# A change to a kernel

A Trainium2 kernel in raw Bass. Each change is traced through the code before it is run; then its result is given, and at the end why.

## The inputs

From the reference program:

~~~python
kernel_name = 'mk_xattn_ffn_d1_seqx_r4_268c5f'
~~~

The reference program's inputs, by name, type and shape:

~~~text
x: float32 [2, 1024, 256]
ctx_1024: float32 [2, 77, 256]
mask_BxSxS2_bk1: bool [2, 1024, 77]
L0_xattn_Wq: float32 [256, 1024]
L0_xattn_Wk: float32 [256, 1024]
L0_xattn_Wv: float32 [256, 1024]
L0_xattn_Wo: float32 [1024, 256]
L0_xattn_bo: float32 [256]
L0_ffn_w1: float32 [8, 704, 256]
L0_ffn_w2: float32 [8, 256, 704]
L0_ffn_w3: float32 [8, 704, 256]
L0_ffn_new_w1: float32 [1, 704, 256]
L0_ffn_new_w2: float32 [1, 256, 704]
L0_ffn_new_w3: float32 [1, 704, 256]
L0_ffn_gate_weight: float32 [8, 256]
L0_ffn_new_gate_weight: float32 [1, 256]
L0_ffn_gate_bias: float32 [1]
~~~

## The kernel

This version passes the check below. Parts that the changes do not touch are left out, as marked.

~~~python
# ... lines 1 to 4 stand in the diff
F32, F16, BF16 = mybir.dt.float32, mybir.dt.float16, mybir.dt.bfloat16
I32, U32, U8 = mybir.dt.int32, mybir.dt.uint32, mybir.dt.uint8
ALU = mybir.AluOpType
ACT = mybir.ActivationFunctionType
AX = mybir.AxisListType
P = 128
B, N, D = 2, 1024, 256
T = B * N
J = 77
HEADS, DH = 16, 64
INNER = HEADS * DH
HJ = HEADS * J
HJP = 1280
NCH = HJP // P
PAIRS = HEADS // 2
PJ = 2 * J
KD = D // P
E9 = 9
HID = 704
HC = 6
HB = 2 * HID // P
HCUT = HID // P * P
NT = T // P
# ... lines 28 to 31 left out
WC = W13C + HC * D
EARLY = 7
SLOTS = 3
# ... lines 35 to 38 left out
QC = WC // 4
SC_H = [6, 6, 4]
LN_EPS = 1e-5
SP_P, SP_B, SP_W = 1024.0, 64.0, 64.0
MASKED = -3.0e38
Z_ONE = 16.635532
C_ID, C_TRI, C_IOTA, C_LT, C_TOK, C_P = 0, 128, 256, 384, 465, 481
C_ALL = 483
def at_least(eng, sem, n):
    if n > 0:
        eng.wait_ge(sem, n)
def build(nc, x, ctxT, mask, wq, wk, wv, wo, bo, wt, gate, gbias, consts, out):
    with ExitStack() as ctx:
        def sb(name, shape, dt):
            return ctx.enter_context(nc.sbuf_tensor(name, shape, dt))
        def sem(name):
            return ctx.enter_context(nc.semaphore(name))
        def sems(name, n):
            return [sem(f"{name}{k}") for k in range(n)]
# ... lines 58 to 61 left out
        idb = sb("idb", [P, P], BF16)
        trib = sb("trib", [P, P], BF16)
        onesb = sb("onesb", [P, P], BF16)
        iota16 = sb("iota16", [P, P], F16)
        bo_b = sb("bo_b", [P, D], F32)
        gb_b = sb("gb_b", [P, E9], F32)
# ... lines 68 to 73 stand in the diff
        idx_all = sb("idx_all", [P, NF], U32)
        cw_all = sb("cw_all", [P, NF], F32)
        eid = sb("eid", [P, NF], I32)
        stage = sb("stage", [P, SLOTS, QC], F32)
        WORK = 37328
        work = sb("work", [P, WORK], mybir.dt.uint8)
        ps = ctx.enter_context(nc.psum_tensor("ps", [P, 8, 512], F32))
        def view(base, off, shape, dt):
            n = int(np.prod(shape)) * mybir.dt.size(dt)
            v = base[:, off:off + n].bitcast(dt)
            names = "abcd"[:len(shape)]
            if len(shape) > 1:
                v = v.rearrange(f"p ({' '.join(names)}) -> p {' '.join(names)}", **dict(zip(names[1:], shape[1:])))
            return v, off + n
# ... lines 88 to 97 left out
        a_hi, o = lview(o, [KD, B, HJ], F16)
        a_lo, o = lview(o, [KD, B, HJ], F16)
# ... lines 100 to 104 left out
        b_hi, o = lview(o, [B, NCH, D], F16)
# ... lines 106 to 109 left out
        assert o <= v1_end, (o, v1_end)
        o = 0
        ebuf1, o = view(work, o, [HJP], F32)
# ... lines 113 to 119 stand in the diff
        x1b, o = view(work, o, [2, D], F32)
        xn2b, o = view(work, o, [2, D], F32)
        xn2t, o = view(work, o, [KD, P], F32)
        ROUTE = o
        xbuf, o = view(work, o, [2, D], F32)
        xnb, o = view(work, o, [2, D], F32)
# ... lines 126 to 162 left out
        def pview(off, shape, dt):
            n = int(np.prod(shape)) * mybir.dt.size(dt)
            v = pro[:, off // 2:(off + n) // 2].bitcast(dt)
            names = "abcd"[:len(shape)]
            if len(shape) > 1:
                v = v.rearrange(f"p ({' '.join(names)}) -> p {' '.join(names)}", **dict(zip(names[1:], shape[1:])))
            return v, off + n
        o = 0
        wq_sb, o = pview(o, [INNER // P, D], F32)
        wk_sb, o = pview(o, [KD, INNER], F32)
        wv_sb, o = pview(o, [KD, INNER], F32)
# ... lines 174 to 180 stand in the diff
        held = con[:, C_TRI + 4 * NT + 12:C_TRI + 4 * NT + 12 + NF].bitcast(I32)
        assert 4 * NT + 12 + NF <= P
        x_all = w_all[:, 0:NT * D * 2].bitcast(F32).rearrange("p (i d) -> p i d", d=D)
        R = {}
# ... lines 185 to 193 left out
        ]:
            if name == "sel":
                assert o <= ROUTE_MID, (o, ROUTE_MID)
            if name == "slot":
                R["ecmp"], _ = view(work, o, [NF2, E9], F32)
            if name == "u1":
                R["ueq2"], o2 = view(work, o, [2, NT, NF2], F16)
# ... lines 201 to 208 stand in the diff
        stats1, stat1_ok, rstd1 = sem("stats1"), sem("stat1_ok"), sem("rstd1")
        vz_ok, kv_mm, k_ok = (sem(n) for n in ("vz_ok", "kv_mm", "k_ok"))
        v_half = sems("v_half", 2)
        a_mm, a_hi_ok, a_lo_ok = sem("a_mm"), sem("a_hi_ok"), sem("a_lo_ok")
        b_mm, b_hi_ok, b_lo_ok = sem("b_mm"), sem("b_hi_ok"), sem("b_lo_ok")
        w_in = sems("w_in", SLOTS)
        w_sc_ok, w_hi_ok, w_lo_ok = sem("w_sc_ok"), sem("w_hi_ok"), sem("w_lo_ok")
        x_in, xr_in = sems("x_in", 2), sems("xr_in", 2)
        x1_out, xn2_out, xn2_late = sems("x1_out", 2), sems("xn2_out", 2), sems("xn2_late", 2)
        xn_ok, xt_mm, xh_ok, xl_ok, sc_mm = (sem(n) for n in ("xn_ok", "xt_mm", "xh_ok", "xl_ok", "sc_mm"))
        max_ok, sub_ok, exp_ok, sum_ok, rec_ok, norm_ok = (sem(n) for n in (
# ... lines 220 to 223 left out
        rt = sem("rt")
        cut_ok, max8_ok = sem("cut_ok"), sem("max8_ok")
        x0_mm, x0h_ok, x0l_ok = sem("x0_mm"), sem("x0h_ok"), sem("x0l_ok")
        s16_ok, rank_mm, top_ok, sig_ok, v1_ok, u1_ok, v2_ok, map_mm, idx_ok, eid_ok, tab_ok, held_ok = (sem(n) for n in (
            "s16_ok", "rank_mm", "top_ok", "sig_ok", "v1_ok", "u1_ok", "v2_ok", "map_mm", "idx_ok", "eid_ok", "tab_ok", "held_ok"))
        zero_ok, zero_out, clear = sem("zero_ok"), sem("zero_out"), sem("clear")
        g_in, s_out = sems("g_in", 2), sems("s_out", 2)
        fxh_ok, fxl_ok, w13_mm, silu_ok, h_ok = (sem(n) for n in (
            "fxh_ok", "fxl_ok", "w13_mm", "silu_ok", "h_ok"))
        hh_ok, hl_ok, w2_mm, y_ok = (sem(n) for n in ("hh_ok", "hl_ok", "w2_mm", "y_ok"))
# ... lines 234 to 240 stand in the diff
            return 0 <= s - lag < NT
        def cap(n):
            return min(n, NT)
        F_FIRST, F_LAST = -3, NF + 5
        Y_BANKS = (7, 4)
# ... lines 246 to 251 left out
        W_LAST = W_STEP + 2 * EARLY - W_PRE // 2
        def on_w(n):
            return W_STEP <= n < W_LAST
        def w_at(n):
            return W_PRE + 2 * (n - W_STEP)
# ... lines 257 to 263 stand in the diff
            return w_all[:, off:off + QC]
        def stored(eng, i):
            if i < 0:
                return
            if i < K1:
# ... lines 269 to 284 stand in the diff
        def map_of(ph):
            if ph == 0:
                return [ps[:, ID_BANK[0], 0:NF1]] + [ps[:, CW_BANK, v * NF1:(v + 1) * NF1] for v in range(2)]
            return [ps[:, ID_BANK[1], v * NF2:(v + 1) * NF2] for v in range(3)]
        block = ctx.enter_context(nc.Block())
        @block.sync
        def _(sp):
            half = INNER // 2
            sp.dma_start(ctx_sb, ctxT.rearrange("(k p) j -> p k j", p=P)).then_inc(ctx_in, 16)
            for g in range(2):
                sp.dma_start(wk_sb[:, :, g * half:(g + 1) * half],
                             wk[:, g * half:(g + 1) * half].rearrange("(k p) n -> p k n", p=P)).then_inc(wk_in[g], 16)
            x_tiles = x.rearrange("(i p) d -> p i d", p=P)
# ... lines 298 to 303 stand in the diff
                if g == 0:
# ... lines 305 to 316 stand in the diff
            for rows in (slice(T, T + P), slice(T + P, TR)):
                sp.dma_start(acc[rows, :], zero).then_inc(zero_out, 16)
                sp.dma_start(xn2_rows[rows, :], zero).then_inc(zero_out, 16)
# ... lines 320 to 329 stand in the diff
            def load_xr(i):
                at_least(sp, x1_ok, i - 1)
                sp.dma_start(xrb[:, i % 2], xv[i]).then_inc(xr_in[i % 2], 16)
            def store_x1(i):
                sp.wait_ge(x1_ok, i + 1)
                sp.dma_start(acc[i * P:(i + 1) * P, :], x1b[:, i % 2]).then_inc(x1_out[i % 2], 16)
            def store_xn2(i):
                sp.wait_ge(xn2_ok, i + 1)
                landed = xn2_out[i % 2] if i < K1 else xn2_late[i % 2]
                sp.dma_start(xn2_rows[i * P:(i + 1) * P, :], xn2b[:, i % 2]).then_inc(landed, 16)
            def step(n):
                if on(n, -2) and n >= 0:
                    load_x(n + 2)
                if on(n, LAG_X1 + 1):
                    store_x1(n - LAG_X1 - 1)
                if on(n, LAG_G):
                    store_xn2(n - LAG_G)
                if on(n, 1):
                    load_xr(n - 1)
                if n == 1:
                    load_w(W_PRE - 1)
                if W_STEP <= n + 1 < W_LAST:
                    load_w(w_at(n + 1))
                    load_w(w_at(n + 1) + 1)
                if n == W_LAST:
                    load_w(4 * EARLY)
# ... lines 356 to 363 stand in the diff
            store_xn2(NT - 4)
            store_x1(NT - 2)
            store_xn2(NT - 3)
            load_w(4 * EARLY + 3)
            store_x1(NT - 1)
            store_xn2(NT - 2)
            def turn_hidden(t):
                at_least(sp, w2_mm, t - 1)
                sp.wait_ge(hl_ok, t + 1)
                sp.dma_start_transpose(out=ht[:, t % 2], in_=hs[:, t % 2]).then_inc(ht_in[t % 2], 16)
# ... lines 374 to 398 left out
            for k in range(2):
                sp.wait_ge(s_out[k], 16 * (NF // 2))
        @block.tensor
        def _(pe):
            def head_values(w, m, bank):
                for k in range(KD):
# ... lines 405 to 445 stand in the diff
            pe.wait_ge(cpy, 1)
            warm(WARM, WARM_BANK)
            pe.wait_ge(ctx_in, 16)
            for m in range(PAIRS):
# ... lines 450 to 459 stand in the diff
            def scores(i):
                par, b = i % 2, i // TPB
                pe.wait_ge(xl_ok, i + 1)
                h0 = 0
                for c, nh in enumerate(SC_H):
# ... lines 465 to 469 left out
                    for k in range(KD):
                        for lhs, rhs in ((x_h, a_hi_f), (x_l, a_hi_f), (x_h, a_lo_f)):
                            col = b * HJ + k * B * HJ + h0 * J
                            mm = pe.matmul(dst, lhs[:, par, k, :], rhs[:, col:col + w], start=False,
                                           stop=(k == KD - 1 and rhs is a_lo_f))
                    mm.then_inc(sc_mm, 1)
                    h0 += nh
            def prob_turn(i):
                pe.wait_ge(norm_ok, i + 1)
# ... lines 479 to 484 stand in the diff
                    mm.then_inc(pt_mm, 1)
            def project(i):
                b = i // TPB
                at_least(pe, x1_ok, i)
                for c in range(NCH):
                    if c % 4 == 0:
                        pe.wait_ge(pl_ok, 3 * i + c // 4 + 1)
                    for n, (lhs, rhs) in enumerate(((pt_h, b_hi_f), (pt_l, b_hi_f), (pt_h, b_lo_f))):
                        col = b * (NCH * D) + c * D
                        mm = pe.matmul(ps[:, 6, 0:D], lhs[:, c, :], rhs[:, col:col + D],
                                       start=(c == 0 and n == 0), stop=(c == NCH - 1 and n == 2))
                mm.then_inc(out_mm, 1)
            def gate_turn(i):
# ... lines 498 to 501 left out
                for k in range(KD):
                    mm = pe.transpose(ps[:, 7, k * P:(k + 1) * P], xn2b[:, i % 2, k * P:(k + 1) * P], con[:, C_ID:C_ID + P])
# ... lines 504 to 510 left out
            def ranks(ph):
# ... lines 512 to 517 left out
                for i in range(n):
                    mm = pe.matmul(rank[:, (i + 1) * E9:].rearrange("p (i e) -> p i e", e=E9), onesb[:],
                                   s16[:, i, :].unsqueeze(1).to_broadcast([P, n - i, E9]), start=False, stop=(i == n - 1),
                                   skip_group_check=True)
                mm.then_inc(rank_mm, 1)
            def first_ids():
                for q in range(2 * K1):
                    pe.wait_ge(v1_ok, q // K1 + 1)
                    mm = pe.matmul(map_of(0)[0], vhot1[:, q, :], R["u1"][:, q // K1, q % K1, 0, :],
                                   start=(q == 0), stop=(q == 2 * K1 - 1))
                mm.then_inc(map_mm, 1)
            def first_weights():
                pe.wait_ge(u1_ok, 1)
                for q in range(2 * K1):
                    mm = pe.matmul(ps[:, CW_BANK, 0:2 * NF1], vhot1[:, q, :],
                                   R["u1"][:, q // K1, q % K1, 1:3, :].rearrange("p v t -> p (v t)"),
                                   start=(q == 0), stop=(q == 2 * K1 - 1))
                mm.then_inc(map_mm, 1)
            def second_map():
                for q in range(2 * NT):
                    pe.wait_ge(v2_ok, q // 8 + 1)
                    hot = vhot2a[:, q, :] if q < V2 else vhot2b[:, q - V2, :]
                    mm = pe.matmul(ps[:, ID_BANK[1], 0:3 * NF2], hot, u2[:, q // NT, q % NT].rearrange("p v t -> p (v t)"),
                                   start=(q == 0), stop=(q == 2 * NT - 1))
# ... lines 542 to 558 stand in the diff
                    pe.wait_ge(b_lo_ok, NCH)
                if on(n, 0) and n not in (0, 1):
                    scores(n)
                if n == LAG_G:
                    pe.wait_ge(bc_in, 48)
                if n == NT - 1:
                    gate_logits(n - LAG_G)
                elif on(n, LAG_G):
                    gate_turn(n - LAG_G)
                if on(n, LAG_OUT):
                    project(n - LAG_OUT)
                if on(n, LAG_G) and n != NT - 1:
                    gate_logits(n - LAG_G)
            def first_turn():
                pe.wait_ge(g_in[0], 16)
                pe.wait_ge(pl_ok, 3 * NT)
                for k in range(KD):
                    mm = pe.transpose(ps[:, X0_BANK, k * P:(k + 1) * P], xg[:, 0, k * P:(k + 1) * P], con[:, C_ID:C_ID + P])
                mm.then_inc(x0_mm, 1)
            def drain():
# ... lines 579 to 585 left out
                pe.wait_ge(sub_ok, 3 * NT)
                warm(WARM_IDS, WARM_LATE)
                first_ids()
                gate_logits(NT + 1 - LAG_G)
                warm(WARM_OUT, WARM_LATE)
                project(NT - 1)
                first_turn()
                gate_turn(NT - 3)
# ... lines 594 to 603 stand in the diff
            for n in range(NT):
                step(n)
# ... lines 606 to 608 left out
            def up(t, wbase, after_gates):
# ... lines 610 to 613 left out
                half = HID // 2
                for c in range(4):
# ... lines 616 to 619 left out
                    for k in range(KD):
                        for n, (block, pl) in enumerate(((k, 0), (KD + k, 0), (k, 1))):
                            off = pl * WC + k * 2 * HID + c * half
                            mm = pe.matmul(ps[:, c, 0:half], xt[:, t % 2, block, :], weights(wbase + off, half),
# ... lines 624 to 663 left out
                    down(s - 2, eids.pop(s - 2) * (2 * WC))
        @block.scalar
# ... lines 666 to 689 stand in the diff
                act.wait_ge(w_sc_ok, c + 1)
                act.activation(w_chunk(c, 0), stage[:, c % SLOTS, :], ACT.Copy).then_inc(w_hi_ok, 1)
            def w_direct(c):
                act.wait_ge(w_in[c % SLOTS], c // SLOTS * 16 + 16)
                act.activation(w_chunk(c, 0), stage[:, c % SLOTS, :], ACT.Copy, scale=SP_W).then_inc(w_hi_ok, 1)
            def x_high(i):
                act.wait_ge(xt_mm, i + 1)
                at_least(act, sc_mm, 3 * (i - 1))
                act.activation(x_h[:, i % 2], ps[:, 7, 0:D].rearrange("p (k t) -> p k t", k=KD), ACT.Copy).then_inc(xh_ok, 1)
            def exp(i):
                act.wait_ge(sub_ok, 3 * i + 3)
                act.activation(ebuf[i % 2][:, 0:HJ], ebuf[i % 2][:, 0:HJ], ACT.Exp, scale=DH ** -0.5).then_inc(exp_ok, 1)
            def p_high(i):
                at_least(act, out_mm, i)
                for g, (c0, c1) in enumerate(((0, 4), (4, 8), (8, 10))):
                    act.wait_ge(pt_mm, 3 * i + g + 1)
                    act.activation(pt_h[:, c0:c1, :], ps[:, 3 + g, 0:(c1 - c0) * P].rearrange("p (c t) -> p c t", t=P),
                                   ACT.Copy, scale=SP_P).then_inc(ph_ok, 1)
            def gate_copy(i):
                act.wait_ge(xn2t_mm, i + 1)
                at_least(act, gate_mm, i)
                act.activation(xn2t, ps[:, 7, 0:D].rearrange("p (k t) -> p k t", k=KD), ACT.Copy).then_inc(xn2t_ok, 1)
            def sigmoids():
# ... lines 713 to 736 stand in the diff
                    w_high(w_at(n))
                    w_high(w_at(n) + 1)
                if n == LAG_G:
# ... lines 740 to 762 stand in the diff
            gate_copy(NT - LAG_G)
            w_direct(4 * EARLY)
            p_high(NT - 1)
            gate_copy(NT + 1 - LAG_G)
            w_direct(4 * EARLY + 1)
# ... lines 768 to 774 left out
            def silu(t):
                at_least(act, hl_ok, t - 1)
                for c in range(2):
                    act.wait_ge(w13_mm, 4 * t + c + 1)
                    act.activation(sg[:, t % 2, c * HID // 2:(c + 1) * HID // 2], ps[:, c, 0:HID // 2], ACT.Silu,
                                   scale=1.0 / SP_W).then_inc(silu_ok, 1)
# ... lines 781 to 824 left out
        def _(dve):
            dve.memset(onesb[:], 1.0)
            dve.memset(xn2t, 0.0).then_inc(zero_ok, 1)
            dve.memset(ebuf[0][:, HJ:HJP], 0.0)
            dve.memset(ebuf[1][:, HJ:HJP], 0.0)
# ... lines 830 to 868 stand in the diff
                                  ALU.subtract).then_inc(xl_ok, 1)
            def score_banks():
                h0 = 0
                for c, nh in enumerate(SC_H):
                    yield h0, nh, ps[:, c, 0:nh * J].rearrange("p (h j) -> p h j", j=J)
                    h0 += nh
            def maxima(i):
                for c, (h0, nh, src) in enumerate(score_banks()):
                    dve.wait_ge(sc_mm, 3 * i + (c + 1))
                    dve.tensor_reduce(mx[:, i % 2, h0:h0 + nh], src, AX.X, ALU.max).then_inc(max_ok, 1)
# ... lines 879 to 990 left out
                link(dve.tensor_scalar(r["first"], r["cex"], float(NF1), float(P), ALU.min, ALU.mult))
                link(dve.tensor_tensor(slot, rank[:, 0:n, :], by_expert(r["first"], n), ALU.add))
# ... lines 993 to 1041 left out
                link(dve.scalar_tensor_tensor(out=r["first"], in0=r["cex"], scalar=float(P), in1=r["g128"], op0=ALU.mult,
                                              op1=ALU.subtract))
# ... lines 1044 to 1052 left out
                pf = r["pf"].rearrange("p k i -> p (k i)")[:, 8 * g:8 * g + 8]
                row_hot(hot, pf, 8).then_inc(v2_ok, 1)
            def step(n):
# ... lines 1056 to 1062 stand in the diff
                    x_low(n + 1)
                if on(n, LAG_X1):
                    residual(n - LAG_X1)
                if on(n, 0):
                    maxima(n)
                if on(n, LAG_X1):
                    stats(n - LAG_X1)
                if on(n, 0):
# ... lines 1071 to 1100 stand in the diff
            def first_low():
                dve.wait_ge(x0h_ok, 1)
                dve.tensor_tensor(xt[:, 0, KD:2 * KD, :], ps[:, X0_BANK, 0:D].rearrange("p (k t) -> p k t", k=KD),
                                  xt[:, 0, 0:KD, :], ALU.subtract).then_inc(x0l_ok, 1)
            def drain():
                dve.wait_ge(xt_mm, NT)
# ... lines 1107 to 1131 left out
                stats(NT - 1)
                aggregate(NT - 1)
                normalise2(NT - 2)
# ... lines 1135 to 1149 stand in the diff
            def first_shares():
                shares()
                link(tile_value(r["u1"][:, :, :, 1, :], ueq1, 1, K1, NF1))
                tile_value(r["u1"][:, :, :, 2, :], ueq1, 2, K1, NF1).then_inc(u1_ok, 1)
            def fx_low(t):
                dve.wait_ge(fxh_ok, t)
                dve.tensor_tensor(xs[:, t % 2, D:2 * D], xg[:, t % 2], xs[:, t % 2, 0:D], ALU.subtract).then_inc(fxl_ok, 1)
            def hidden(t):
                for c in range(2):
                    cols = slice(c * HID // 2, (c + 1) * HID // 2)
# ... lines 1160 to 1217 left out
                    held_of(1)
            for n in range(F_FIRST, F_LAST):
# ... lines 1220 to 1241 stand in the diff
            def norm(i):
                pool.wait_ge(rec_ok, i + 1)
                e3 = ebuf[i % 2][:, 0:HJ].rearrange("p (h j) -> p h j", j=J)
                pool.tensor_tensor(e3, e3, rr[:, i % 2].unsqueeze(2).to_broadcast([P, HEADS, J]), ALU.mult).then_inc(norm_ok, 1)
            def bias(i):
                pool.wait_ge(xr_in[i % 2], (i // 2) * 16 + 16)
                pool.tensor_tensor(xrb[:, i % 2], xrb[:, i % 2], bo_b[:], ALU.add).then_inc(xb_ok, 1)
# ... lines 1249 to 1253 left out
            def step(n):
                if n == 2:
                    pool.wait_ge(bc_in, 48)
                if on(n, 2):
                    bias(n - 2)
                if on_w(n - 1):
                    w_low(w_at(n - 1) + 1)
                if n == 0:
                    w_low(0)
                    w_low(1)
                if on(n, 1):
# ... lines 1265 to 1277 stand in the diff
            pool.wait_ge(zero_out, 64)
            pool.wait_ge(pt_mm, 3 * NT)
# ... lines 1280 to 1335 left out
def kernel(**inputs):
# ... lines 1337 to 1360 left out
    ins, args = {}, []
    for name, v in arrays.items():
        v = np.ascontiguousarray(v)
        ins["in_" + name] = v
        args.append(nc.dram_tensor("in_" + name, v.shape, mybir.dt.from_np(v.dtype), kind="ExternalInput").ap())
# ... lines 1366 to 1369 left out
~~~

## The check

Each version is built for the chip and then run in the instruction-level simulator with its race detector on. The run must end, and the outputs must be finite and agree with the reference within bounds. A version can fail by a data race, a semaphore race, a deadlock, NaN or inf, wrong values, a read of memory that it has not written, or a refusal by the build. The simulator fills memory that was never written with NaN and refuses most reads of bytes that still belong to an earlier tile.

## Change 1, to the kernel above

~~~diff
--- before.py
+++ after.py
@@ -1,4 +1,5 @@
 from contextlib import ExitStack
+import itertools
 import numpy as np
 import concourse.bass as bass
 from concourse import mybir
@@ -68,6 +69,8 @@
         gate_sb = sb("gate_sb", [P, KD, E9], F32)
         mv_all = sb("mv_all", [P, NT, 2], F32)
         rstd_all = sb("rstd_all", [P, NT], F32)
+        nmr_all = sb("nmr_all", [P, NT], F32)
+        st_all = sb("st_all", [P, 4, 6], F32)
         mhalf = sb("mhalf", [P, NT], F32)
         eps = sb("eps", [P, 1], F32)
         lg = sb("lg", [P, NT, E9], F32)
@@ -113,7 +116,6 @@
         mask32, _ = view(work, o, [NT * J // 4], U32)
         mask8 = mask32.bitcast(U8).rearrange("p (i j) -> p i j", j=J)
         pt_h, o = view(work, o, [NCH, P], F16)
-        st_all, _ = view(work, o, [NT * 6], F32)
         pt_l, o = view(work, o, [NCH, P], F16)
         b_lo, o = view(work, o, [B, NCH, D], F16)
         xrb, o = view(work, o, [2, D], F32)
@@ -174,7 +176,7 @@
         wo_sb, o = pview(o, [INNER // P, D], F32)
         ctx_sb, o = pview(o, [KD, B * J], F32)
         kt, o = pview(o, [PAIRS, B * J], F32)
-        vz, o = pview(o, [2, B, HJP], F32)
+        vz, o = pview(o, [3, B, HJP], F32)
         assert o <= 5 * 2 * WC * 2, o
         top_val = con[:, C_TRI:C_TRI + 2 * NT + 6]
         top_idx = con[:, C_TRI + 2 * NT + 6:C_TRI + 4 * NT + 12].bitcast(U32)
@@ -201,8 +203,9 @@
             R[name], o = view(work, o, shape, dt)
             o = (o + 3) // 4 * 4
         assert max(o, o2) <= ROUTE_END, (o, o2, ROUTE_END)
-        con_in, bc_in, ctx_in, wv_in, mask_in = (sem(n) for n in ("con_in", "bc_in", "ctx_in", "wv_in", "mask_in"))
-        wk_in, wq_in, wo_in, xall_in = sems("wk_in", 2), sems("wq_in", 4), sems("wo_in", 2), sems("xall_in", 3)
+        con_in, bc_in, ctx_in, mask_in = (sem(n) for n in ("con_in", "bc_in", "ctx_in", "mask_in"))
+        wk_in, wq_in, wv_in = sems("wk_in", 2), sems("wq_in", 4), sems("wv_in", 2)
+        wo_in, xall_in, half_mm = sems("wo_in", 2), sems("xall_in", 3), sem("half_mm")
         setup = sem("setup")
         cpy = sem("cpy")
         mask_ok = sem("mask_ok")
@@ -234,7 +237,7 @@
         xt_in, ht_in = sems("xt_in", 2), sems("ht_in", 2)
         xv = x.rearrange("(i p) d -> i p d", p=P)
         LAG_OUT, LAG_X1, LAG_XN2, LAG_G = 2, 3, 4, 5
-        A_FIRST, A_LAST, W_STEP = -2, NT + LAG_G, 2
+        W_STEP = 2
         W_PRE = 4
         WARM, WARM_IDS, WARM_OUT = 40, 30, 16
         def on(s, lag):
@@ -257,7 +260,7 @@
         def w_place(c):
             if c < W_PRE:
                 return 4 * EARLY - W_PRE + c
-            return c - W_PRE if c < 4 * EARLY else c
+            return (c - W_PRE + 4) % (4 * EARLY - 4) if c < 4 * EARLY else c
         def w_chunk(c, plane):
             q = w_place(c)
             off = (q // 4) * 2 * WC + plane * WC + (q % 4) * QC
@@ -269,16 +272,20 @@
                 eng.wait_ge(xn2_out[i % 2], 16 * (i // 2 + 1))
             else:
                 eng.wait_ge(xn2_late[i % 2], 16 * ((i - K1) // 2 + 1))
-        def chunk_pairs(c):
-            return range(c * P // PJ, min((c * P + P - 1) // PJ, PAIRS - 1) + 1)
-        def b_bank(c):
-            return ps[:, B_BANKS[c], :].rearrange("p (b d) -> p b d", b=B)
-        K_BANKS, A_BANKS, V_BANKS, B_BANKS = (0, 1, 6, 7), (2, 3, 4, 5, 0, 1), (3, 4, 5, 6), (3, 4, 5, 6, 3, 4, 5, 6, 0, 1)
+        def head_col(h):
+            return (h % 2 * PAIRS + h // 2) * J
+        def chunk_heads(c, r):
+            base = r * PAIRS * J
+            lo, hi = max(c * P - base, 0), min((c + 1) * P - base, PAIRS * J)
+            return range(lo // J, (hi - 1) // J + 1) if lo < hi else range(0)
+        def b_bank(k):
+            return ps[:, B_BANKS[k], :].rearrange("p (b d) -> p b d", b=B)
+        K_BANKS, A_BANKS, V_BANKS = (4, 5, 6, 7), (0, 1, 2, 3), (4, 5, 6)
+        B_CHUNKS, B_BANKS = (0, 5, 1, 6, 2, 8, 3, 7, 9, 4), (3, 4, 5, 6, 3, 4, 3, 4, 5, 6)
         RANK_BANK, ID_BANK, CW_BANK, X0_BANK = (0, 5), (1, 6), 5, 4
-        A_TURN = 4
         WARM_BANK, WARM_LATE = 5, 2
-        B_CUTS = (0, 4, NCH)
         X_CUTS = (0, 2, 4, NT)
+        S_CUTS = (0, 2, 4, 8, 12, NT)
         def rank_of(ph):
             n = (K1 if ph == 0 else NT) + 1
             return ps[:, RANK_BANK[ph], 0:n * E9].rearrange("p (i e) -> p i e", e=E9)
@@ -298,6 +305,9 @@
             def load_x_all(g):
                 i0, i1 = X_CUTS[g], X_CUTS[g + 1]
                 sp.dma_start(x_all[:, i0:i1], x_tiles[:, i0:i1]).then_inc(xall_in[g], 16)
+            def load_wv(g):
+                sp.dma_start(wv_sb[:, :, g * half:(g + 1) * half],
+                             wv[:, g * half:(g + 1) * half].rearrange("(k p) n -> p k n", p=P)).then_inc(wv_in[g], 16)
             for g in range(4):
                 sp.dma_start(wq_sb[:, 2 * g:2 * g + 2],
                              wq[2 * g * P:2 * (g + 1) * P].rearrange("(m p) n -> p m n", p=P)).then_inc(wq_in[g], 16)
@@ -305,12 +315,19 @@
                     load_x_all(0)
                 if g == 1:
                     sp.dma_start(con[:], consts).then_inc(con_in, 16)
+                    load_wv(0)
+            load_wv(1)
             sp.dma_start(mask32, mask).then_inc(mask_in, 16)
             load_x_all(1)
-            sp.dma_start(wv_sb, wv.rearrange("(k p) n -> p k n", p=P)).then_inc(wv_in, 16)
             for g in range(2):
                 sp.dma_start(wo_sb[:, 4 * g:4 * g + 4],
                              wo[g * half:(g + 1) * half].rearrange("(m p) n -> p m n", p=P)).then_inc(wo_in[g], 16)
+            def load_w(c):
+                at_least(sp, w_lo_ok, c - SLOTS + 1)
+                q = w_place(c)
+                sp.dma_start(stage[:, c % SLOTS, :], wt[q // 4, :, q % 4 * QC:(q % 4 + 1) * QC]).then_inc(w_in[c % SLOTS], 16)
+            for c in range(W_PRE - 1):
+                load_w(c)
             load_x_all(2)
             sp.wait_ge(zero_ok, 1)
             zero = xn2t.rearrange("p k t -> p (k t)")
@@ -320,10 +337,6 @@
             sp.dma_start(bo_b[:], bo.partition_broadcast(P)).then_inc(bc_in, 16)
             sp.dma_start(gb_b[:], gbias.partition_broadcast(P)).then_inc(bc_in, 16)
             sp.dma_start(gate_sb[:], gate.rearrange("(k p) e -> p k e", p=P)).then_inc(bc_in, 16)
-            def load_w(c):
-                at_least(sp, w_lo_ok, c - SLOTS + 1)
-                q = w_place(c)
-                sp.dma_start(stage[:, c % SLOTS, :], wt[q // 4, :, q % 4 * QC:(q % 4 + 1) * QC]).then_inc(w_in[c % SLOTS], 16)
             def load_x(i):
                 at_least(sp, xn_ok, i - 1)
                 sp.dma_start(xbuf[:, i % 2], xv[i]).then_inc(x_in[i % 2], 16)
@@ -356,8 +369,6 @@
                     load_w(4 * EARLY + 1)
                 if n == W_LAST + 1:
                     load_w(4 * EARLY + 2)
-            for c in range(W_PRE - 1):
-                load_w(c)
             for n in range(NT + 1):
                 step(n)
             store_x1(NT - 3)
@@ -405,41 +416,49 @@
                     mm = pe.matmul(ps[:, bank, 0:B * J], w[:, k, m * P:(m + 1) * P], ctx_sb[:, k, :],
                                    start=(k == 0), stop=(k == KD - 1))
                 mm.then_inc(kv_mm, 1)
-            def key_side(m0, m1):
-                for m in range(m0, m1):
-                    pe.wait_ge(k_ok, PAIRS if m >= 2 else m + 1)
-                    pe.wait_ge(wq_in[m // 2], 16)
-                    at_least(pe, a_lo_ok, 2 * m - 4)
-                    for k in range(KD):
-                        for r in range(2):
-                            rows = slice(r * DH, (r + 1) * DH)
-                            mm = pe.matmul(ps[:, A_BANKS[2 * (m % 3) + r], k * B * J:(k + 1) * B * J],
-                                           wq_sb[rows, m, k * P:(k + 1) * P], kt[rows, m, :], start=(k == 0),
-                                           stop=(k == KD - 1), skip_group_check=True)
-                            if k == KD - 1:
-                                mm.then_inc(a_mm, 1)
-            def value_side():
-                pe.wait_ge(wv_in, 16)
-                for m in range(PAIRS):
+            def key_side(m):
+                pe.wait_ge(k_ok, PAIRS if m >= 2 else m + 1)
+                pe.wait_ge(wq_in[m // 2], 16)
+                at_least(pe, a_lo_ok, 2 * m - 2)
+                for k in range(KD):
                     for r in range(2):
-                        at_least(pe, v_half[r], m - 3)
-                    head_values(wv_sb, m, V_BANKS[m % 4])
-            def make_b(c0, c1):
-                for c in range(c0, c1):
-                    if c < 8:
-                        at_least(pe, b_lo_ok, c - 3)
-                    else:
-                        pe.wait_ge(sub_ok, 3 + c - 7)
-                    pairs = chunk_pairs(c)
-                    pe.wait_ge(wo_in[pairs[-1] // 4], 16)
-                    for r in range(2):
-                        pe.wait_ge(v_half[r], PAIRS)
-                    for b in range(B):
-                        for m in pairs:
-                            mm = pe.matmul(b_bank(c)[:, b], vz[:, m % 2, b, c * P:(c + 1) * P], wo_sb[:, m, :],
-                                           start=(b == 0 and m == pairs[0]),
-                                           stop=(b == B - 1 and m == pairs[-1]), skip_group_check=True)
-                    mm.then_inc(b_mm, 1)
+                        rows = slice(r * DH, (r + 1) * DH)
+                        mm = pe.matmul(ps[:, A_BANKS[2 * (m % 2) + r], k * B * J:(k + 1) * B * J],
+                                       wq_sb[rows, m, k * P:(k + 1) * P], kt[rows, m, :], start=(k == 0),
+                                       stop=(k == KD - 1), skip_group_check=True)
+                        if k == KD - 1:
+                            mm.then_inc(a_mm, 1)
+            def value_side(m):
+                pe.wait_ge(wv_in[m // (PAIRS // 2)], 16)
+                for r in range(2):
+                    at_least(pe, v_half[r], m - 2)
+                head_values(wv_sb, m, V_BANKS[m % 3])
+            def make_b(g):
+                at_least(pe, b_lo_ok, (0, 0, 2, 6, 6)[g])
+                chunks = B_CHUNKS[2 * g:2 * g + 2]
+                todo = []
+                for k, c in zip((2 * g, 2 * g + 1), chunks):
+                    own = [(k, c, r, b, m) for r in range(2) for b in range(B) for m in chunk_heads(c, r)]
+                    todo.append(own)
+                terms = [t for pair in itertools.zip_longest(*todo) for t in pair if t]
+                for g2 in sorted({m // 4 for _, _, _, _, m in terms}):
+                    pe.wait_ge(wo_in[g2], 16)
+                for r in range(2):
+                    pe.wait_ge(v_half[r], PAIRS)
+                first, last = [t[0] for t in todo], [t[-1] for t in todo]
+                turn = {(t[0], t[2]): t for t in terms}
+                for t in terms:
+                    k, c, r, b, m = t
+                    rows = slice(r * DH, (r + 1) * DH)
+                    if r == 1 and (k, 0) in turn and turn[k, 0] is not None:
+                        pe.wait_ge(half_mm, 1)
+                        turn[k, 0] = None
+                    mm = pe.matmul(b_bank(k)[:, b], vz[rows, m % 3, b, c * P:(c + 1) * P], wo_sb[rows, m, :],
+                                   start=(t in first), stop=(t in last), skip_group_check=True)
+                    if t in last:
+                        mm.then_inc(b_mm, 1)
+                    elif t is turn.get((k, 0)) and (k, 1) in turn:
+                        mm.then_inc(half_mm, 1)
             def warm(n, bank):
                 for _ in range(n):
                     pe.matmul(ps[:, bank, 0:P], onesb[:], onesb[:], start=True, stop=True)
@@ -450,10 +469,10 @@
                 pe.wait_ge(wk_in[m // (PAIRS // 2)], 16)
                 at_least(pe, k_ok, m - 3)
                 head_values(wk_sb, m, K_BANKS[m % 4])
-            key_side(0, A_TURN)
             def norm_turn(i):
                 pe.wait_ge(xn_ok, i + 1)
                 at_least(pe, lg_ok, i - 1 - LAG_G)
+                at_least(pe, xl_ok, i)
                 for k in range(KD):
                     mm = pe.transpose(ps[:, 7, k * P:(k + 1) * P], xnb[:, i % 2, k * P:(k + 1) * P], con[:, C_ID:C_ID + P])
                 mm.then_inc(xt_mm, 1)
@@ -479,6 +498,8 @@
                 for g, c0 in enumerate((0, 4, 8)):
                     at_least(pe, ph_ok, 3 * i + g - 2)
                     at_least(pe, pl_ok, 3 * i + g - 2)
+                    if i == 0 and g == 2:
+                        pe.wait_ge(b_lo_ok, NCH - 1)
                     for c in range(c0, min(c0 + 4, NCH)):
                         mm = pe.transpose(ps[:, 3 + g, (c % 4) * P:(c % 4 + 1) * P], ebuf[i % 2][:, c * P:(c + 1) * P],
                                           con[:, C_ID:C_ID + P])
@@ -542,17 +563,16 @@
                 mm.then_inc(map_mm, 1)
             def step(n):
                 if n == LAG_OUT:
-                    pe.wait_ge(b_lo_ok, NCH - 3)
+                    pe.wait_ge(b_lo_ok, NCH - 2)
                 if n == NT - 1:
                     gate_turn(n - LAG_G)
                 if on(n, LAG_OUT):
                     prob_turn(n - LAG_OUT)
                 if n in (0, 1):
                     scores(n)
-                    if n == 0:
-                        value_side()
                     norm_turn(n + 1)
-                    make_b(*B_CUTS[n:n + 2])
+                    for g in range(3 * n, 3 + 2 * n):
+                        make_b(g)
                 elif on(n, -1):
                     norm_turn(n + 1)
                 if n == LAG_OUT:
@@ -594,10 +614,18 @@
                 gate_logits(NT - 3)
                 gate_turn(NT - 2)
                 gate_logits(NT - 2)
+            for m in range(3):
+                key_side(m)
+            value_side(0)
+            key_side(3)
             pe.wait_ge(con_in, 16)
-            for n in range(A_FIRST, 0):
-                step(n)
-            key_side(A_TURN, PAIRS)
+            norm_turn(0)
+            value_side(1)
+            for m in range(4, PAIRS):
+                key_side(m)
+                value_side(m - 2)
+            for m in (6, 7):
+                value_side(m)
             pe.wait_ge(a_lo_ok, HEADS)
             pe.wait_ge(setup, 1)
             pe.wait_ge(mask_ok, 1)
@@ -666,24 +694,29 @@
         def _(act):
             def a_high(h):
                 act.wait_ge(a_mm, h + 1)
-                act.activation(a_hi[:, :, :, h * J:(h + 1) * J],
-                               ps[:, A_BANKS[h % 6], 0:KD * B * J].rearrange("p (k b j) -> p k b j", k=KD, b=B),
+                act.activation(a_hi[:, :, :, head_col(h):head_col(h) + J],
+                               ps[:, A_BANKS[h % 4], 0:KD * B * J].rearrange("p (k b j) -> p k b j", k=KD, b=B),
                                ACT.Copy).then_inc(a_hi_ok, 1)
             def v_even(m):
-                rows, j0 = slice(0, DH), m * PJ
+                rows, j0 = slice(0, DH), head_col(2 * m)
                 act.wait_ge(kv_mm, PAIRS + m + 1)
-                act.activation(vz[rows, m % 2, :, j0:j0 + J],
-                               ps[rows, V_BANKS[m % 4], 0:B * J].rearrange("p (b j) -> p b j", b=B),
+                act.activation(vz[rows, m % 3, :, j0:j0 + J],
+                               ps[rows, V_BANKS[m % 3], 0:B * J].rearrange("p (b j) -> p b j", b=B),
                                ACT.Copy).then_inc(v_half[0], 1)
             for m in range(PAIRS):
                 act.wait_ge(kv_mm, m + 1)
                 act.activation(kt[:, m, :], ps[:, K_BANKS[m % 4], 0:B * J], ACT.Copy).then_inc(k_ok, 1)
-            for h in range(2 * A_TURN):
-                a_high(h)
-            def b_high(c0, c1):
-                for c in range(c0, c1):
-                    act.wait_ge(b_mm, c + 1)
-                    act.activation(b_hi[:, :, c, :], b_bank(c), ACT.Copy, scale=SP_B).then_inc(b_hi_ok, 1)
+            def b_high(g):
+                act.wait_ge(b_mm, 2 * g + 2)
+                for k in (2 * g, 2 * g + 1):
+                    act.activation(b_hi[:, :, B_CHUNKS[k], :], b_bank(k), ACT.Copy, scale=SP_B).then_inc(b_hi_ok, 1)
+            def normalise(i):
+                at_least(act, x_in[i % 2], (i // 2) * 16)
+                at_least(act, xt_mm, i - 1)
+                act.wait_ge(rstd1, 4 * sum(i >= c for c in S_CUTS[:-1]))
+                src = x_all[:, i] if i < 2 else xbuf[:, i % 2]
+                act.activation(xnb[:, i % 2], src, ACT.Identity, bias=nmr_all[:, i:i + 1],
+                               scale=rstd_all[:, i:i + 1]).then_inc(xn_ok, 1)
             def w_high(c):
                 act.wait_ge(w_in[c % SLOTS], c // SLOTS * 16 + 16)
                 act.activation(stage[:, c % SLOTS, :], stage[:, c % SLOTS, :], ACT.Copy, scale=SP_W).then_inc(w_sc_ok, 1)
@@ -713,24 +746,33 @@
                 act.wait_ge(top_ok, NT)
                 act.activation(R["sgm"], top_val[:, 0:2 * NT].rearrange("p (i k) -> p k i", k=2), ACT.Sigmoid).then_inc(sig_ok, 1)
             def step(n):
+                if n == 0:
+                    w_high(0)
+                    x_high(1)
+                    b_high(0)
+                    w_high(1)
+                    exp(0)
+                    normalise(2)
+                    b_high(1)
+                    b_high(2)
+                    return
+                if n == 1:
+                    w_high(2)
+                    x_high(2)
+                    normalise(3)
+                    w_high(W_PRE - 1)
+                    exp(1)
+                    b_high(3)
+                    b_high(4)
+                    return
                 if on(n, LAG_OUT):
                     p_high(n - LAG_OUT)
-                if n == 0:
-                    act.wait_ge(vz_ok, 1)
-                    for m in range(4):
-                        v_even(m)
-                    exp(n)
-                    for m in range(4, PAIRS):
-                        v_even(m)
                 if on(n, -1):
                     x_high(n + 1)
-                if n == -1:
-                    for h in range(2 * A_TURN, HEADS):
-                        a_high(h)
                 if n == W_STEP:
-                    act.wait_ge(stat1_ok, 3)
-                if n == W_STEP + 2:
                     act.wait_ge(b_mm, NCH)
+                if n == W_STEP + (4 * EARLY - 4 - W_PRE) // 2:
+                    act.wait_ge(stat1_ok, len(S_CUTS) - 1)
                 if n == NT - 1:
                     gate_copy(n - LAG_G)
                 if on_w(n):
@@ -740,23 +782,32 @@
                     act.wait_ge(zero_out, 64)
                 if on(n, LAG_G) and n != NT - 1:
                     gate_copy(n - LAG_G)
-                if n == 0:
-                    for c in range(W_PRE - 1):
-                        b_high(c, c + 1)
-                        w_high(c)
-                    b_high(W_PRE - 1, B_CUTS[1])
-                if n == 1:
-                    b_high(B_CUTS[1], B_CUTS[1] + 2)
-                if on(n, 0) and n > 0:
+                if on(n, -2):
+                    normalise(n + 2)
+                if on(n, 0):
                     exp(n)
-                if n == 1:
-                    b_high(B_CUTS[1] + 2, NCH)
-                    w_high(W_PRE - 1)
             def first_high():
                 act.wait_ge(x0_mm, 1)
                 act.activation(xt[:, 0, 0:KD, :], ps[:, X0_BANK, 0:D].rearrange("p (k t) -> p k t", k=KD),
                                ACT.Copy).then_inc(x0h_ok, 1)
-            for n in range(A_FIRST, NT):
+            def key_pair(m):
+                a_high(2 * m)
+                a_high(2 * m + 1)
+            act.wait_ge(vz_ok, 1)
+            for m in range(3):
+                key_pair(m)
+            v_even(0)
+            normalise(0)
+            key_pair(3)
+            v_even(1)
+            normalise(1)
+            x_high(0)
+            for m in range(4, PAIRS):
+                key_pair(m)
+                v_even(m - 2)
+            for m in (6, 7):
+                v_even(m)
+            for n in range(NT):
                 step(n)
             act.wait_ge(sc_mm, 3 * NT)
             p_high(NT - 2)
@@ -830,39 +881,33 @@
             dve.memset(mhalf[:], -0.5)
             dve.memset(eps[:], LN_EPS).then_inc(cpy, 1)
             def v_odd(m):
-                rows, j0 = slice(DH, P), m * PJ + J
+                rows, j0 = slice(DH, P), head_col(2 * m + 1)
                 dve.wait_ge(kv_mm, PAIRS + m + 1)
-                dve.tensor_copy(vz[rows, m % 2, :, j0:j0 + J],
-                                ps[rows, V_BANKS[m % 4], 0:B * J].rearrange("p (b j) -> p b j", b=B)).then_inc(v_half[1], 1)
-            def b_low(c0, c1):
-                for c in range(c0, c1):
-                    dve.wait_ge(b_hi_ok, c + 1)
-                    dve.scalar_tensor_tensor(out=b_lo[:, :, c, :], in0=b_bank(c), scalar=SP_B, in1=b_hi[:, :, c, :],
+                dve.tensor_copy(vz[rows, m % 3, :, j0:j0 + J],
+                                ps[rows, V_BANKS[m % 3], 0:B * J].rearrange("p (b j) -> p b j", b=B)).then_inc(v_half[1], 1)
+            def b_low(g):
+                for k in (2 * g, 2 * g + 1):
+                    c = B_CHUNKS[k]
+                    dve.wait_ge(b_hi_ok, k + 1)
+                    dve.scalar_tensor_tensor(out=b_lo[:, :, c, :], in0=b_bank(k), scalar=SP_B, in1=b_hi[:, :, c, :],
                                              op0=ALU.mult, op1=ALU.subtract).then_inc(b_lo_ok, 1)
-            def stats1_of(i):
-                dve.bn_stats(st_all[:, i * 6:(i + 1) * 6], x_all[:, i, :]).then_inc(stats1, 1)
-            def aggregate1(i0, i1):
+            def stats1_of(i0, i1):
                 for i in range(i0, i1):
+                    dve.bn_stats(st_all[:, i % 4], x_all[:, i, :]).then_inc(stats1, 1)
+            def aggregate1(g):
+                for i in range(*S_CUTS[g:g + 2]):
                     dve.wait_ge(stats1, i + 1)
-                    ins = dve.bn_aggr(mv_all[:, i, :], st_all[:, i * 6:(i + 1) * 6])
+                    ins = dve.bn_aggr(mv_all[:, i, :], st_all[:, i % 4])
                 ins.then_inc(stat1_ok, 1)
-            def a_low(h0, h1):
-                for h in range(h0, h1):
+            def a_low(m):
+                for h in (2 * m, 2 * m + 1):
                     dve.wait_ge(a_hi_ok, h + 1)
-                    src = ps[:, A_BANKS[h % 6], 0:KD * B * J].rearrange("p (k b j) -> p k b j", k=KD, b=B)
-                    dve.tensor_tensor(a_lo[:, :, :, h * J:(h + 1) * J], src, a_hi[:, :, :, h * J:(h + 1) * J],
-                                      ALU.subtract).then_inc(a_lo_ok, 1)
+                    src = ps[:, A_BANKS[h % 4], 0:KD * B * J].rearrange("p (k b j) -> p k b j", k=KD, b=B)
+                    cols = slice(head_col(h), head_col(h) + J)
+                    dve.tensor_tensor(a_lo[:, :, :, cols], src, a_hi[:, :, :, cols], ALU.subtract).then_inc(a_lo_ok, 1)
             dve.wait_ge(xall_in[0], 16)
-            for i in range(X_CUTS[1]):
-                stats1_of(i)
-            aggregate1(0, X_CUTS[1])
-            a_low(0, 2)
-            def normalise(i):
-                at_least(dve, x_in[i % 2], (i // 2) * 16)
-                at_least(dve, xt_mm, i - 1)
-                src = x_all[:, i] if i < 2 else xbuf[:, i % 2]
-                dve.tensor_scalar(xnb[:, i % 2], src, mv_all[:, i:i + 1, 0], rstd_all[:, i:i + 1], ALU.subtract,
-                                  ALU.mult).then_inc(xn_ok, 1)
+            stats1_of(0, 2)
+            aggregate1(0)
             def x_low(i):
                 dve.wait_ge(xh_ok, i + 1)
                 dve.tensor_tensor(x_l[:, i % 2], ps[:, 7, 0:D].rearrange("p (k t) -> p k t", k=KD), x_h[:, i % 2],
@@ -1056,7 +1101,12 @@
                 if on(n, 1):
                     sums(n - 1)
                 if n == 1:
-                    b_low(B_CUTS[1], B_CUTS[1] + 2)
+                    b_low(1)
+                    b_low(2)
+                    dve.wait_ge(xall_in[2], 16)
+                    stats1_of(4, 6)
+                if n == 2:
+                    b_low(4)
                 if on(n, LAG_OUT):
                     p_low(n - LAG_OUT)
                 if on(n, -1) and n not in (0, 1):
@@ -1071,30 +1121,22 @@
                     shift(n)
                 if on(n, LAG_X1):
                     aggregate(n - LAG_X1)
-                if n == 0:
-                    dve.wait_ge(vz_ok, 1)
-                    for m in range(PAIRS):
-                        v_odd(m)
                 if n in (0, 1):
                     x_low(n + 1)
-                if n == 0:
-                    dve.wait_ge(rstd1, 4)
-                if n == 2:
-                    dve.wait_ge(rstd1, 6)
-                if on(n, -2):
-                    normalise(n + 2)
                 if on(n, LAG_XN2):
                     normalise2(n - LAG_XN2)
                 if n == 0:
-                    dve.wait_ge(xall_in[2], 16)
-                    for c in range(B_CUTS[1]):
-                        b_low(c, c + 1)
-                        for i in range(X_CUTS[2] + 3 * c, X_CUTS[2] + 3 * c + 3):
-                            stats1_of(i)
-                    aggregate1(X_CUTS[2], NT)
+                    b_low(0)
                 if n == 1:
-                    b_low(B_CUTS[1] + 2, NCH)
+                    stats1_of(6, 8)
+                    aggregate1(2)
+                    b_low(3)
                     dve.wait_ge(bc_in, 48)
+                for g in (3, 4):
+                    if n in (4 * g - 9, 4 * g - 8):
+                        stats1_of(4 * g + 2 * (n - 4 * g + 9) - 4, 4 * g + 2 * (n - 4 * g + 9) - 2)
+                    if n == 4 * g - 8:
+                        aggregate1(g)
                 if on(n, LAG_G):
                     logits(n - LAG_G)
                     pick(n - LAG_G)
@@ -1135,15 +1177,21 @@
                 logits(NT - 3)
                 pick(NT - 3)
                 w_rest(4 * EARLY + 1)
-            dve.wait_ge(rstd1, 2)
-            step(A_FIRST)
-            a_low(2, 2 * A_TURN)
-            step(A_FIRST + 1)
-            a_low(2 * A_TURN, HEADS)
+            dve.wait_ge(vz_ok, 1)
+            for m in range(3):
+                a_low(m)
+            v_odd(0)
+            a_low(3)
+            v_odd(1)
+            x_low(0)
+            for m in range(4, PAIRS):
+                a_low(m)
+                v_odd(m - 2)
+            for m in (6, 7):
+                v_odd(m)
             dve.wait_ge(xall_in[1], 16)
-            for i in range(X_CUTS[1], X_CUTS[2]):
-                stats1_of(i)
-            aggregate1(X_CUTS[1], X_CUTS[2])
+            stats1_of(2, 4)
+            aggregate1(1)
             for n in range(NT):
                 step(n)
             drain()
@@ -1220,22 +1268,25 @@
                 fstep(n)
         @block.gpsimd
         def _(pool):
-            def rstd_first(i0, i1, n):
-                pool.wait_ge(stat1_ok, n + 1)
-                pool.tensor_scalar(rstd_all[:, i0:i1], mv_all[:, i0:i1, 1], LN_EPS, None, ALU.add).then_inc(rstd1, 1)
-                pool.wait_ge(rstd1, 2 * n + 1)
-                pool.tensor_tensor(rstd_all[:, i0:i1], rstd_all[:, i0:i1], mhalf[:, i0:i1], ALU.pow).then_inc(rstd1, 1)
+            def rstd_first(g):
+                i = slice(*S_CUTS[g:g + 2])
+                pool.wait_ge(stat1_ok, g + 1)
+                pool.tensor_scalar(rstd_all[:, i], mv_all[:, i, 1], LN_EPS, None, ALU.add).then_inc(rstd1, 1)
+                pool.tensor_scalar(nmr_all[:, i], mv_all[:, i, 0], -1.0, None, ALU.mult).then_inc(rstd1, 1)
+                pool.wait_ge(rstd1, 4 * g + 2)
+                pool.tensor_tensor(rstd_all[:, i], rstd_all[:, i], mhalf[:, i], ALU.pow).then_inc(rstd1, 1)
+                pool.wait_ge(rstd1, 4 * g + 3)
+                pool.tensor_tensor(nmr_all[:, i], nmr_all[:, i], rstd_all[:, i], ALU.mult).then_inc(rstd1, 1)
             pool.memset(vz, 0.0).then_inc(vz_ok, 1)
             pool.wait_ge(con_in, 16)
             pool.tensor_copy(idb[:], con[:, C_ID:C_ID + P])
             pool.tensor_copy(trib[:], con[:, C_TRI:C_TRI + P])
             pool.tensor_copy(iota16[:], con[:, C_IOTA:C_IOTA + P]).then_inc(setup, 1)
             pool.wait_ge(cpy, 1)
-            rstd_first(0, X_CUTS[1], 0)
+            rstd_first(0)
             pool.wait_ge(mask_in, 16)
-            pool.wait_ge(xn_ok, 1)
             pool.tensor_scalar(maskb, mask8, MASKED, None, ALU.mult).then_inc(mask_ok, 1)
-            rstd_first(X_CUTS[1], X_CUTS[2], 1)
+            rstd_first(1)
             def w_low(c):
                 pool.wait_ge(w_hi_ok, c + 1)
                 pool.tensor_tensor(w_chunk(c, 1), stage[:, c % SLOTS, :], w_chunk(c, 0), ALU.subtract).then_inc(w_lo_ok, 1)
@@ -1265,13 +1316,15 @@
                     norm(n - 1)
                 if n == 1:
                     w_low(2)
-                    rstd_first(X_CUTS[2], NT, 2)
+                    rstd_first(2)
                     w_low(W_PRE - 1)
+                if n in (5, 9):
+                    rstd_first(n // 4 + 2)
                 if on_w(n):
                     w_low(w_at(n))
                 if on(n, LAG_X1):
                     rstd(n - LAG_X1)
-            for n in range(A_FIRST, NT + 1):
+            for n in range(NT + 1):
                 step(n)
             bias(NT - 1)
             pool.wait_ge(idx_ok, 1)
~~~

### Trace

1. The hunks in order:
- `itertools` import; `nmr_all` [P,16] F32 and `st_all` [P,4,6] F32 become own SBUF tensors, and the `work` alias of `st_all` goes.
- `vz` gets three slots.
- `wv_in` becomes a pair; `half_mm` is new; `A_FIRST` and `A_LAST` go.
- `w_place` rotates the chunks.
- `head_col` and `chunk_heads` appear; K, A, V and B bank tables change; `S_CUTS` is added.
- SP: `wv` in halves, `load_w(0..2)` earlier.
- PE: `key_side`, `value_side`, `make_b`, an `xl_ok` wait in `norm_turn`, a bank 5 wait in `prob_turn`, new order.
- ACT: `normalise` moves here, steps 0 and 1 are written out, waits at `W_STEP` change.
- DVE: stats on four slots, `b_low` by pairs, new order.
- Pool: `rstd_first` makes `nmr_all`; the `xn_ok` wait before the mask goes.

2. Space. `pro` holds 4*8192 + 1232 + 4928 + 3*2*1280*4 = 69648 bytes against 5*2*4352*2 = 87040, so the assert holds. The new tensors add 64 + 96 bytes; the full SBUF total cannot be formed from the printed lines. Two more semaphores are small against the 256 on the core, of which some are reserved.

3. Weight places. `(c - 4 + 4) % 24` gives c=4→4, c=23→23, c=24..27→0..3; c=0..3 give 24..27. It is a permutation, and `load_w` reads `wt` by the same `q`. `x_all` covers F16 columns 0..8191, inside expert 0's 8704. Does a weight overwrite x too early? Expert 0 begins at c=24, n=12, where ACT waits `stat1_ok` 5, all five groups. Places 4 to 23 can overlap prologue data; c=4 goes at n=2 after `act.wait_ge(b_mm, NCH)`, the end of every projection matmul. The base of `pro` is left out; its five-expert bound fits experts 1 to 5. Pool's low plane follows `w_hi_ok`.

4. Head order. `head_col(h) = (h%2*8 + h//2)*77` puts even heads at 0..615 and odd ones at 616..1231. Both A planes and `vz` use it. The mask has no head axis, and maxima and sums are per head, so the order is consistent if B's rows match.

5. B contents. Chunk 0 takes m=0,1, chunk 5 odd m=0,1. Chunk 4 (512..639) takes even m=6,7 and odd m=0. Chunk 9 has r=1, columns 536..615, m=6,7. Could one slot hold two heads of a chunk? 128 columns span at most three consecutive m, distinct mod 3. In chunk 4 slot 0 holds even 6 on rows 0..63 and odd 0 on rows 64..127, but each matmul reads only `rows`, and the rest is zero from Pool's memset, which precedes both writers through `vz_ok`. `wo_sb[rows, m]` is head 2m+r. Values agree.

6. Row tiles. r=0 and r=1 matmuls use different row tiles, and the Trainium skill (PSUM) says such writes into one bank must not overlap. Pairs (0,5), (1,6), (2,8), (3,7) go to two banks, one r per bank. k=9 (chunk 4) mixes them in bank 6. Its `own` list puts r=0 first; `turn[(9,0)]` is the last r=0 term and increments `half_mm`; the first r=1 term waits for 1 and sets the entry to None. The collision is closed, and the increment precedes the wait on PE. `start` fires once per bank, so b=1 overwrites clear bits and chunk 4's r=1 terms accumulate.

7. B bank reuse. Banks by k are 3,4,5,6,3,4,3,4,5,6. k=4,5 wait `b_lo_ok` 2; k=6,7 wait 6; k=8,9 wait 6 where 4 suffices. Before k=0, `a_lo_ok` 16 and both `v_half` 8 are met. ACT waits `b_mm` 2g+2, so finishing order inside a pair is immaterial; DVE waits `b_hi_ok` k+1. `prob_turn(0)` takes banks 3,4 after 8 and bank 5 (k=8) after 9; `project` takes 6 after 10.

8. K, A and V banks. K is 4..7, A 0..3, V 4..6. `key_side(2)` reuses banks 0,1 after `a_lo_ok` 2, and `key_side(7)` waits 12. `k_ok` 8 at m=2 precedes V in bank 4 and the transpose in bank 7. `value_side(3)` waits for both `v_half` to reach 1, `value_side(7)` for 5. ACT reads partitions 0..63 and DVE 64..127, different quadrants.

9. Prologue cycle? PE: key 0,1,2, value 0, key 3, norm 0, value 1, key 4, value 2. ACT: K copies, pairs 0..2, v0, normalise 0, pair 3, v1, normalise 1, `x_high(0)`. DVE: low 0..2, v0, low 3, v1, `x_low(0)`. Key 3 needs `a_lo_ok` 4, key 4 needs 6, key 5 needs 8, all earlier in DVE's order. Normalise 0 needs `rstd1` 4, from Pool after `stat1_ok` 1, independent of PE. No cycle.

10. Steps 0 and 1. ACT `b_high(2)` needs `b_mm` 6; PE's third group needs `b_lo_ok` 2; DVE's `b_low(0)` needs `b_hi_ok` 2, issued earlier by ACT. In step 1 DVE does `b_low(1)`, `b_low(2)`, giving 6, before `maxima(1)`; PE's groups 3 and 4 raise `b_mm` to 10; ACT's last two `b_high` follow `exp(1)`. `w_high(3)` needs `load_w(3)`, which needs `w_lo_ok` 1 from Pool's step 0. At n=2 `b_low(4)` follows `sums(1)`, whose exponential is already issued. All finish.

11. Statistics. Group 3: n=3 tiles 8,9; n=4 tiles 10,11. Group 4: n=7 tiles 12,13; n=8 tiles 14,15. Slots are i%4; tile 4 overwrites slot 0 after `bn_aggr` of tile 0 in DVE's queue, and tile 12 after tile 8's. The Trainium skill (PSUM) calls the VectorE queue strict FIFO; that alone is not completion, but between each aggregation and the overwrite of its slot DVE waits on an increment of its own later work (`max_ok` in `shift`). Each aggregation waits `stats1` i+1. Pool does groups 3, 4 at n=5, 9; ACT needs them at n=6, 10, with thresholds 16 and 20.

12. `normalise`. `nmr` is -mean, then times rstd, with waits at 4g+2 and 4g+3; ACT computes x*rstd + nmr, the same value. Who orders ACT's read of `x_all`? DVE waited `xall_in`, then `stat1_ok`, then `rstd1`. `xbuf` reloads wait `xn_ok` i-1; `xnb` reuse waits `xt_mm` i-1. Routing data placed over `xbuf` follows `dve.wait_ge(xt_mm, NT)`, which implies every ACT normalise.

13. The removed `xn_ok` wait before `maskb`: where `maskb` lies is left out; its source waits `mask_in`, and PE waits `mask_ok`. The added `xl_ok` i wait in `norm_turn` is met by `x_low(i-1)` in DVE step i-2, so it closes.

14. No fault appears. The riskiest new access is chunk 4's r=1 matmul into bank 6, closed by `pe.wait_ge(half_mm, 1)`. The residual risk is in unprinted placement and space. The forecast is a pass.

Verdict before the run: it passes the check (chance of passing: 83 in 100).

### Result

The version passed the check.

## Why change 1 passed

A near version failed with a data race:

~~~text
PsumBankConflict: PSUM bank conflict (core 0): PE WRITE(ps) and the earlier PE WRITE(ps) both use PSUM bank 6, partitions 0-31, and nothing orders them: the earlier instruction is PE instruction #200 and engine PE is only synchronized with PE instructions through #157. PSUM collision: two Tensor Engine matmuls from different row tiles (stationary operands at SBUF partitions 0 and 64, tiling mode 64x128) write the same PSUM bank quadrant (partitions 0-127 and 0-127) without ordering. The PE array runs different row tiles of one tiling mode concurrently; on trn2 this is NRT error 1004 (PSUM_COLLISION) at 4 or more fp32 columns per matmul and silently wrong sums at 1-2 columns.
[cut]
~~~

From that version to this one:

~~~diff
--- before.py
+++ after.py
@@ -206,5 +206,5 @@
         con_in, bc_in, ctx_in, mask_in = (sem(n) for n in ("con_in", "bc_in", "ctx_in", "mask_in"))
         wk_in, wq_in, wv_in = sems("wk_in", 2), sems("wq_in", 4), sems("wv_in", 2)
-        wo_in, xall_in = sems("wo_in", 2), sems("xall_in", 3)
+        wo_in, xall_in, half_mm = sems("wo_in", 2), sems("xall_in", 3), sem("half_mm")
         setup = sem("setup")
         cpy = sem("cpy")
@@ -447,11 +447,17 @@
                     pe.wait_ge(v_half[r], PAIRS)
                 first, last = [t[0] for t in todo], [t[-1] for t in todo]
+                turn = {(t[0], t[2]): t for t in terms}
                 for t in terms:
                     k, c, r, b, m = t
                     rows = slice(r * DH, (r + 1) * DH)
+                    if r == 1 and (k, 0) in turn and turn[k, 0] is not None:
+                        pe.wait_ge(half_mm, 1)
+                        turn[k, 0] = None
                     mm = pe.matmul(b_bank(k)[:, b], vz[rows, m % 3, b, c * P:(c + 1) * P], wo_sb[rows, m, :],
                                    start=(t in first), stop=(t in last), skip_group_check=True)
                     if t in last:
                         mm.then_inc(b_mm, 1)
+                    elif t is turn.get((k, 0)) and (k, 1) in turn:
+                        mm.then_inc(half_mm, 1)
             def warm(n, bank):
                 for _ in range(n):
@@ -467,4 +473,5 @@
                 pe.wait_ge(xn_ok, i + 1)
                 at_least(pe, lg_ok, i - 1 - LAG_G)
+                at_least(pe, xl_ok, i)
                 for k in range(KD):
                     mm = pe.transpose(ps[:, 7, k * P:(k + 1) * P], xnb[:, i % 2, k * P:(k + 1) * P], con[:, C_ID:C_ID + P])
~~~

Most at risk is chunk 4, global columns 512 to 639: even heads m=6,7 from rows 0-63 and odd head m=0 from rows 64-127, all summed into bank 6 as k=9. Every other chunk keeps one r. Its six terms run r=0 (four), then r=1 (two). The last r=0 term carries `mm.then_inc(half_mm, 1)`, and `pe.wait_ge(half_mm, 1)` stands before the first r=1 term.

The near version lacks `turn` and `half_mm`. Its message names two PE writes to bank 6, stationary operands at partitions 0 and 64, with PE synchronized only through #157 when the earlier write is #200. It does not name the terms; the likely pair is a k=9 term with r=0 and one with r=1, since the other k in bank 6, k=3, holds only r=1 and k=9 starts after `b_lo_ok` 6. The rule is in the message and in the Trainium skill (PSUM): different row tiles of one tiling mode may not write one bank and quadrant unordered.

The near version also lacked `at_least(pe, xl_ok, i)`. With `normalise` on ACT, `xn_ok` no longer follows DVE's `x_low`, so this wait orders DVE's read of bank 7 before the next transpose. The message does not speak of it; not run alone.

On a chip. No chip run of this version is shown, and a pass in the simulator leaves that open.

The trace in hindsight. The forecast was right. Step 6 decided it, with the right banks, terms and wait. Step 13 has a false part: "met by `x_low(i-1)` in DVE step i-2". For i=1 that would be step -1, which no longer runs; `x_low(0)` stands in the prologue. From i=2 on the count holds. The same step tested `xl_ok` only for being met, and missed that it replaces the order lost when `normalise` left DVE. Steps 2, 3, 12 and 13 lean on unprinted placement or totals: the SBUF sum, the base of `pro`, the routing views, `maskb`. The pass settles those doubts for the simulator.

To carry over. When matmuls are cut to 64-row halves and regrouped, list for each PSUM bank which start rows write it, and look for a semaphore where they change. When an instruction moves to another engine, ask which reads its old queue position had ordered.
